# A change to a kernel

A Trainium2 kernel in raw Bass. Each change is traced through the code before it is run; then its result is given, and at the end why.

## The inputs

The reference program's inputs, by name, type and shape:

~~~text
x: float32 [8, 256, 128]
ctx_1024: float32 [8, 1601, 128]
itok_BxSx64_0_2047: int32 [8, 256, 64]
L0_xattn_Wq: float32 [128, 128]
L0_xattn_bq: float32 [128]
L0_xattn_Wkv: float32 [128, 256]
L0_xattn_bkv: float32 [256]
L0_xattn_Wo: float32 [128, 128]
L0_xattn_bo: float32 [128]
L0_ffn_w1: float32 [8, 352, 128]
L0_ffn_w2: float32 [8, 128, 352]
L0_ffn_w3: float32 [8, 352, 128]
L0_ffn_new_w1: float32 [1, 352, 128]
L0_ffn_new_w2: float32 [1, 128, 352]
L0_ffn_new_w3: float32 [1, 352, 128]
L0_ffn_gate_weight: float32 [8, 128]
L0_ffn_new_gate_weight: float32 [1, 128]
L0_ffn_gate_bias: float32 [1]
L1_xattn_W_q: float32 [128, 128]
L1_xattn_W_kv_down: float32 [128, 128]
L1_xattn_W_kv_up: float32 [256, 128]
L1_xattn_W_out: float32 [128, 128]
L1_ffn_gate_w: float32 [8, 128]
L1_ffn_w_gate: float32 [8, 128, 176]
L1_ffn_w_up: float32 [8, 128, 176]
L1_ffn_w_down: float32 [8, 176, 128]
L1_ffn_sw_gate: float32 [128, 176]
L1_ffn_sw_up: float32 [128, 176]
L1_ffn_sw_down: float32 [176, 128]
L1_ffn_shared_gate_w: float32 [1, 128]
~~~

## The kernel

This version passes the check below. Parts that the changes do not touch are left out, as marked.

~~~python
import numpy as np
import concourse.bass as bass
from concourse import mybir
from contextlib import ExitStack
P = 128
NB, NQ, D = 8, 256, 128
NS = NQ // P
NK = 1601
NK1 = 256
NIDX = 64
H, HD = 16, 8
NP = H // 2
SLOT = 64
KC = (NK + P - 1) // P
KLAST = NK - (KC - 1) * P
# ... lines 16 to 24 left out
NE = 9
I0, I1 = 352, 176
F0, F1 = NE * I0, NE * I1
NC0, NC1 = (F0 + P - 1) // P, (F1 + P - 1) // P
NEG = -1e30
CWP = 32
CWR = 2 * CWP + NE
NPS = 6
# ... lines 33 to 38 stand in the diff
def build(nc, x, ctx_in, itok, Wq, bq, Wkv, bkv, Wo, bo, w1, w2, w3, nw1, nw2, nw3, gw, ngw, gb,
          Wq1, Wd1, Wu1, Wout1, gw1, wg, wu, wd, swg, swu, swd, sgw, out):
    f32, bf16, i32, u32 = mybir.dt.float32, mybir.dt.bfloat16, mybir.dt.int32, mybir.dt.uint32
    ALU, ACT, AX = mybir.AluOpType, mybir.ActivationFunctionType, mybir.AxisListType.X
    k_parts = nc.dram_tensor("k_parts", [3, P, NK], bf16, kind="Internal").ap()
    k1_parts = nc.dram_tensor("k1_parts", [3, P, NK1], bf16, kind="Internal").ap()
    with ExitStack() as es:
        def sb(name, shape, dt=f32):
            return es.enter_context(nc.sbuf_tensor(name, shape, dt))
# ... lines 48 to 54 left out
        gb_bc = sb("gb_bc", [P, NE])
        gT = [sb("gT0", [P, NE]), sb("gT1", [P, NE])]
        gT_nat = [sb("g_nat0", [NE, P]), sb("g_nat1", [NE, P])]
        w1T, w3T, w2T = sb("w1T", [P, F0]), sb("w3T", [P, F0]), sb("w2T", [P, NC0, D])
        wg_sb, wu_sb, wd_sb = sb("wg_sb", [P, F1]), sb("wu_sb", [P, F1]), sb("wd_sb", [P, NC1, D])
        sel = [sb("sel0", [CWR, F0], bf16), sb("sel1", [CWR, F1], bf16)]
# ... lines 61 to 66 left out
        xn, xnT = sb("xn", [P, NS, D]), sb("xnT", [P, NQ])
        stats, mv = sb("stats", [P, NS, 6]), sb("mv", [P, NS, 2])
        veps, rstd, neg_half = (sb(n, [P, NS, 1]) for n in ("veps", "rstd", "neg_half"))
        big = sb("big", [P, 8192])
        onehot = big[:, :].bitcast(bf16).rearrange("p (q r) -> p q r", r=P)
        kf, kres = big[:, 0:NK], big[:, 1602:1602 + NK]
        kpart = [big[:, 3204 + 802 * t:3204 + 802 * (t + 1)].bitcast(bf16)[:, 0:NK] for t in range(3)]
        w1_nat = big[:, 0:NC0 * P].rearrange("p (c d) -> p c d", d=P)
        w3_nat = big[:, 4096:4096 + NC0 * P].rearrange("p (c d) -> p c d", d=P)
        kst = sb("kst", [P, NP, NK + 1], bf16)
        w2_nat = kst[:, :, :].rearrange("p a k -> p (a k)").bitcast(f32)[:, 0:F0]
        k1st = sb("k1st", [P, NP, NK1], bf16)
        vaug, v1aug = sb("vaug", [P, KC, H, V1]), sb("v1aug", [P, KC1, H, V1])
        ctx_sb, ctxT = sb("ctx_sb", [P, KC, D]), sb("ctxT", [P, NK])
        cT = sb("cT", [P, NK1])
        kpart1 = [sb(f"kpart1_{t}", [P, NK1], bf16)[:, :] for t in range(3)]
        qs, qres = sb("qs", [P, NS, H, HD]), sb("qres", [P, NS, H, HD])
# ... lines 84 to 90 stand in the diff
        kf1, kres1 = probs[:, 2, 0:NK1], probs[:, 2, NK1:2 * NK1]
        oT = sb("oT", [P, NQ])
        raw = sb("raw", [P, NS, H, V1])
        att, attT = sb("att", [P, NS, H, HD]), sb("attT", [P, NQ])
# ... lines 95 to 98 left out
        cntT = sb("cntT", [P, KC1, NQ])
        maskT, maskq = sb("maskT", [P, KC1, NQ], bf16), sb("maskq", [P, NS, NK1], bf16)
        lz, le, ls = sb("lz", [P, NS, NE]), sb("le", [P, NS, NE]), sb("ls", [P, NS, NE])
        lneg, lsum, lrec = sb("lneg", [P, NS]), sb("lsum", [P, NS]), sb("lrec", [P, NS])
        top, topi, topf = sb("top", [P, NS, 8]), sb("topi", [P, NS, 8], u32), sb("topf", [P, NS, 8])
        wden, wrec, wtop = sb("wden", [P, NS]), sb("wrec", [P, NS]), sb("wtop", [P, NS, 2])
# ... lines 105 to 111 stand in the diff
        ob = psum("ob", 512)
        quarter = [a0[:, 0:512], a0[:, 512:1024], a1[:, 0:512], a1[:, 512:1024]]
        gu_bank = quarter[0:3]
        cb_bank = bs[0:2]
# ... lines 116 to 121 left out
        def sem(name):
            s = es.enter_context(nc.semaphore(name))
            if first_sem[0] is None:
                first_sem[0] = s.num
            last_sem[0] = s.num
            return s
        last_sem = [None]
        ctx_in_s, x_in, idx_in, kst_in, k1st_in = (sem(n) for n in ("ctx_in", "x_in", "idx_in", "kst_in", "k1st_in"))
        kw_done, kw1_done = sem("kw_done"), sem("kw1_done")
# ... lines 131 to 137 stand in the diff
        mulv, mulp = sem("mulv"), sem("mulp")
        idxf_ready, idxT_psum, idxt_ready, qres_ready, onehot_ready, onehotv_ready, cnt_psum, cnt_ready, maskq_psum, maskq_ready = (
            sem(n) for n in ("idxf_ready", "idxT_psum", "idxt_ready", "qres_ready", "onehot_ready", "onehotv_ready", "cnt_psum", "cnt_ready", "maskq_psum", "maskq_ready"))
        gate_psum, lz_ready, le_ready, cwp_ready, cwT_psum, cwT_ready = (
            [sem(f"{n}{k}") for k in range(2)] for n in ("gate_psum", "lz_ready", "le_ready", "cwp_ready", "cwT_psum", "cwT_ready"))
        gu_ready, th_ready, gt_done, hu_done, cb_ready, hid_ready, down_done = (
            [sem(f"{n}{k}") for k in range(2)] for n in ("gu_ready", "th_ready", "gt_done", "hu_done", "cb_ready", "hid_ready", "down_done"))
        ctxT_psum, ctxT_ready, side_psum, side_act = (sem(n) for n in ("ctxT_psum", "ctxT_ready", "side_psum", "side_act"))
        side1_psum, side1_act = sem("side1_psum"), sem("side1_act")
        kp_ready, kres_ready, kp1_ready, kres1_ready = sem("kp_ready"), sem("kres_ready"), sem("kp1_ready"), sem("kres1_ready")
        dve_step, pool_step, act_step = sem("dve_step"), sem("pool_step"), sem("act_step")
        w_in, w2_in, stage_psum, stage_dve, stage_act, const_ready, pre_dve, kst_one, pre_bv, pre_psum, pre_bo, sel_zero, sel_part, sel_done = (
            sem(n) for n in ("w_in", "w2_in", "stage_psum", "stage_dve", "stage_act", "const_ready", "pre_dve", "kst_one", "pre_bv", "pre_psum", "pre_bo", "sel_zero", "sel_part", "sel_done"))
        xo_free = sem("xo_free")
        met = sem("met")
        round_sems = range(first_sem[0], last_sem[0] + 1)
        go = [sem(f"go{k}") for k in range(4)]
        out_stored = sem("out_stored")
# ... lines 156 to 159 left out
        class Steps:
# ... lines 161 to 167 left out
            def link(self, ins):
                self.do(ins)
                self.wait()
        block = es.enter_context(nc.Block())
        w1b = [(w1T, w1_nat), (w3T, w3_nat)]
        stages = []
        for dst, nat in w1b:
            for c in range(0, NC0, 4):
                src = [nat[0:rows(k, F0), k, :] for k in range(c, min(c + 4, NC0))]
                width = sum(rows(k, F0) for k in range(c, min(c + 4, NC0)))
                stages.append((dst[:, c * P:c * P + width], src))
        for c in range(0, NC0 - 1, 4):
            stages.append((w2T[:, c:c + 4, :].rearrange("p c d -> p (c d)"), [w2_nat[:, k * P:(k + 1) * P] for k in range(c, c + 4)]))
        stages.append((w2T[0:rows(NC0 - 1, F0), NC0 - 1, :], [w2_nat[:, (NC0 - 1) * P:F0]]))
# ... lines 182 to 187 left out
        def _(sp):
# ... lines 189 to 191 left out
            def load_ctx(b):
                sp.dma_start(ctx_sb[:, 0:KC - 1, :],
                             ctx_in[b, 0:(KC - 1) * P, :].rearrange("a (c p) d -> p (a c) d", p=P)).then_inc(ctx_in_s, 16)
                sp.dma_start(ctx_sb[0:KLAST, KC - 1, :],
                             ctx_in[b, (KC - 1) * P:NK, :].rearrange("a k d -> (a k) d")).then_inc(ctx_in_s, 16)
            def spread(parts, scratch, dst, done, filled, ready):
                for t in range(3):
                    sp.wait_ge(ready, t + 1)
                    sp.dma_start(scratch[t], parts[t]).then_inc(done, 16)
                    sp.wait_ge(done, 16 * (t + 1))
                    src = scratch[t].rearrange("(a h d) k -> h d a k", h=2, d=HD)
                    for hh in range(2):
                        for term in range(NT):
                            if KPART[term] == t:
                                r = SLOT * hh + HD * term
                                sp.dma_start(dst[r:r + HD, :, 0:src.shape[3]], src[hh]).then_inc(filled, 16)
# ... lines 208 to 238 left out
            sp.wait_ge(kst_one, 2)
            spread(kpart, k_parts, kst, kw_done, kst_in, kp_ready)
            spread(kpart1, k1_parts, k1st, kw1_done, k1st_in, kp1_ready)
# ... lines 242 to 254 left out
            with sp.Fori(0, NB) as i:
# ... lines 256 to 264 left out
                spread(kpart, k_parts, kst, kw_done, kst_in, kp_ready)
                sp.wait_ge(att_done, 2)
                spread(kpart1, k1_parts, k1st, kw1_done, k1st_in, kp1_ready)
                sp.wait_ge(x_ready, 4)
# ... lines 269 to 275 stand in the diff
        START, LEAD, LAG = 10, 12, 3
        fills0 = [("q", 0)]
        for x in range(NX):
            p, c = divmod(x, KC)
# ... lines 280 to 282 left out
            if c == Q_AT and p + 1 < NP:
                fills0.append(("q", p + 1))
        fills0.append(("c", NP - 1))
        fills1 = [("q", 0)]
        for p in range(NP):
            fills1 += [("e", 2 * p), ("e", 2 * p + 1)]
            if p + 1 < NP:
                fills1.append(("q", p + 1))
            if p >= 2:
                fills1.append(("c", p - 2))
# ... lines 293 to 298 stand in the diff
            return probs[:, x % NPS, :].rearrange("p (h q) -> p h q", h=2)
        @block.tensor
        def _(pe):
# ... lines 302 to 311 left out
            def all_queries(n, layer):
                pe.wait_ge(qst_ready, n)
                for half in range(2):
                    for k in range(8):
                        p, s = divmod(half * 8 + k, NS)
                        m = pe.transpose(all_bank[layer][half][:, k * P:(k + 1) * P],
                                         qst[:, s, 2 * p:2 * p + 2, :].rearrange("p h r -> p (h r)"), identb[:, :])
                    m.then_inc(all_psum, 1)
            def index_T():
                pe.wait_ge(idxf_ready, 1)
                pe.transpose(quarter[3][:, NQ:NQ + P], idx_f[:, :, :].rearrange("p s k -> p (s k)"), ident[:, :]).then_inc(idxT_psum, 1)
# ... lines 323 to 335 left out
            def attend_out(layer, w):
                pe.wait_ge(atT_ready, layer + 1)
# ... lines 338 to 356 stand in the diff
                for s in range(NS):
                    m = pe.matmul(bs[e % 3][:, s * 2 * V1:(s + 1) * 2 * V1], oT[:, s * P:(s + 1) * P], comb[:, :],
                                  start=True, stop=True)
                m.then_inc(b_rdy, 1)
            def scores(x):
                e = fill0["e", x]
                p, c = divmod(x, KC)
                kn = rows(c, NK)
# ... lines 365 to 368 left out
                pe.matmul(bs[e % 3][0:kn, :], kst[:, p, c * P:c * P + kn], qb[:, p % 2, :, :].rearrange("p h q -> p (h q)"),
                          start=True, stop=True).then_inc(b_ready, 1)
            def weigh(g):
                p, j = divmod(g, NG)
                last = min(2 * j + 1, KC - 1)
                pe.wait_ge(b_read, fill0["e", KC * p + last] + 1)
                if j == 0 and p >= 1:
                    pe.wait_ge(oT_ready, p)
                for c in range(2 * j, last + 1):
                    kn = rows(c, NK)
                    for hh in range(2):
                        q = QD * (2 * hh + c % 2)
                        m = pe.matmul(ob[q:q + V1, 0:NQ], vaug[0:kn, c, 2 * p + hh, :],
                                      probs[0:kn, (KC * p + c) % NPS, hh * NQ:(hh + 1) * NQ],
                                      start=(j == 0), stop=(c + 2 >= KC), skip_group_check=True, tile_position=(0, q))
# ... lines 384 to 394 stand in the diff
                        pair_queries(n, fill0[kind, n], m_ready, b_ready, b_read)
                    elif kind == "c":
                        if n == NP - 1:
                            for g in range(weighed[0], NP * NG):
                                weigh(g)
# ... lines 400 to 408 stand in the diff
                pe.drain().then_inc(att_done, 1)
            def context_T(g, read, n):
                if g == 0:
                    pe.wait_ge(ctx_in_s, 32)
                    pe.wait_ge(read, n)
                for c in range(4 * g, min(4 * g + 4, KC)):
                    kn = rows(c, NK)
                    m = pe.transpose(quarter[g][:, (c % 4) * P:(c % 4) * P + kn], ctx_sb[0:kn, c, :], ident[0:kn, 0:kn])
                m.then_inc(ctxT_psum, 1)
            def count(q0, q1):
                if q0 == 0:
                    pe.wait_ge(onehot_ready, NP)
                    pe.wait_ge(onehotv_ready, NP)
# ... lines 422 to 429 left out
            def mask_T():
                pe.wait_ge(x_ready, 2)
                for n in range(NS * KC1):
                    s, c = divmod(n, KC1)
                    m = pe.transpose(ob[:, :].bitcast(bf16)[:, n * P:(n + 1) * P], maskT[:, c, s * P:(s + 1) * P], identb[:, :])
                m.then_inc(maskq_psum, 1)
            def attention1():
                pe.wait_ge(maskq_ready, 1)
                pe.wait_ge(side_act, 8)
                def max_pair(p):
                    bank = (a0, a1)[p % 2]
# ... lines 441 to 444 left out
                    for hh in range(2):
                        o = SLOT * hh
                        cols = bank[:, hh * 512:(hh + 1) * 512].rearrange("p (s k) -> p s k", s=NS)
                        for s in range(NS):
                            pe.matmul(cols[:, s, :], identb[:, :], maskq[:, s, :], start=True, stop=False)
                            m = pe.matmul(cols[:, s, :], qa[o:o + SLOT, p, s, :], k1st[o:o + SLOT, p, :], start=False, stop=True)
# ... lines 451 to 475 left out
                for kind, n in fills1:
# ... lines 477 to 482 left out
                    elif kind == "e":
                        scores1(n)
                        if n % 2 == 1 and n // 2 + 3 < NP:
                            max_pair(n // 2 + 3)
                        if n == NX1 - 1:
                            weigh1(NP - 2)
                    else:
                        if n == NP - 1:
                            weigh1(NP - 1)
                        combine(n, fill1[kind, n], oT1_ready, b1_ready, b1_read)
                pe.drain().then_inc(att_done, 1)
            def next_keys(g):
# ... lines 495 to 498 left out
                n = min(MMAX, NK - g * MMAX)
                pe.matmul(side_bank[g % 2][:, 0:n], wkv_sb[:, 0:D], ctxT[:, g * MMAX:g * MMAX + n],
                          start=True, stop=True).then_inc(side_psum, 1)
            def next_values(g0, g1):
                for g in range(g0, g1):
                    pe.wait_ge(side_act, g + 3)
                    for c in range(4 * g, min(4 * g + 4, KC)):
                        kn = rows(c, NK)
# ... lines 507 to 512 left out
            def next_keys1():
                pe.wait_ge(side1_act, 1)
                pe.matmul(side_bank[1][:, 0:NK1], wu1T[:, 0:D], cT[:, :], start=True, stop=True).then_inc(side1_psum, 1)
                for c in range(KC1):
                    m = pe.matmul(side_bank[0][:, c * P:(c + 1) * P], cT[:, c * P:(c + 1) * P], wu1T[:, D:2 * D], start=True, stop=True)
# ... lines 518 to 524 stand in the diff
                m.then_inc(gate_psum[l], 1)
                if l == 0:
                    count(COUNT[3], P)
                def gate_up(c):
                    if c >= 3:
                        pe.wait_ge(hu_done[l], c - 2)
                    n = rows(c, ftot)
                    pe.matmul(gu_bank[c % 3][0:n, 0:NQ], wga[:, c * P:c * P + n], xnT[:, :], start=True, stop=True)
                    pe.matmul(gu_bank[c % 3][0:n, NQ:2 * NQ], wua[:, c * P:c * P + n], xnT[:, :], start=True, stop=True).then_inc(gu_ready[l], 1)
                def weights(c):
                    if c >= 2:
                        pe.wait_ge(hid_ready[l], c - 1)
                    n = rows(c, ftot)
                    pe.matmul(cb_bank[c % 2][0:n, 0:NQ], sel[l][:, c * P:c * P + n], cwT[:, :], start=True, stop=True).then_inc(cb_ready[l], 1)
                def down(c):
                    pe.wait_ge(hid_ready[l], c + 1)
                    n = rows(c, ftot)
                    for s in range(NS):
                        m = pe.matmul(ob[:, s * P:(s + 1) * P], hid[0:n, c % 4, s * P:(s + 1) * P], wda[0:n, c, :],
                                      start=(c == 0 and s == 0), stop=(c == nch - 1), skip_group_check=True)
                    m.then_inc(down_done[l], 1)
                if l == 0:
                    next_keys(0)
                else:
                    next_latent1()
# ... lines 550 to 581 stand in the diff
            for g, (dst, srcs) in enumerate(stages):
                if g >= 4:
                    pe.wait_ge((stage_dve, stage_act)[g % 2], (g - 4) // 2 + 1)
# ... lines 585 to 589 left out
                m.then_inc(stage_psum, 1)
            for k in range(2):
                pe.wait_ge((stage_dve, stage_act)[k], (len(stages) + 1 - k) // 2)
# ... lines 593 to 595 left out
            for g in range(4):
                context_T(g, stage_dve, 1)
# ... lines 598 to 631 left out
        def _(act):
            steps = Steps(act, act_step)
            def copy(o, i):
                return act.activation(o, i, ACT.Copy)
            def all_queries(n, layer):
                for half in range(2):
                    act.wait_ge(all_psum, n + half + 1)
                    copy(qa[:, 4 * half:4 * half + 4, :, :].rearrange("p a s q -> p (a s q)"), all_bank[layer][half]).then_inc(all_read, 1)
            def pair_queries(p, e, b_rdy, b_rd):
                act.wait_ge(b_rdy, e + 1)
                act.activation(qb[0:SLOT, p % 2, 0, :], bsb[e % 3][0:SLOT, 0:NQ], ACT.Copy)
                copy(qb[SLOT:P, p % 2, 1, :], bsb[e % 3][SLOT:P, 0:NQ]).then_inc(b_rd, 1)
            def evacuate(p, pv, o_rdy, count):
                act.wait_ge(pv, count)
                copy(oT[:, :], ob[:, 0:NQ]).then_inc(o_rdy, 1)
# ... lines 647 to 650 left out
            def attention0():
                for kind, n in fills0:
# ... lines 653 to 659 left out
                    else:
# ... lines 661 to 665 left out
                        act.activation(probs[0:kn, n % NPS, :], bs[e % 3][0:kn, :], ACT.Exp).then_inc(b_read, 1)
                        if c == O_AT and p >= 1:
                            evacuate(p - 1, pv_done, oT_ready, NG * p)
            def attention1():
                all_queries(0, 1)
                for kind, n in fills1:
# ... lines 672 to 678 left out
                    else:
# ... lines 680 to 682 left out
                        act.activation(probs[:, n % NPS, :], bs[e % 3][:, :], ACT.Exp).then_inc(b1_read, 1)
                        if n % 2 == 0 and n >= 4:
                            evacuate(n // 2 - 2, pv1_done, oT1_ready, n // 2 - 1)
            def next_keys(g):
                n = min(MMAX, NK - g * MMAX)
                act.wait_ge(side_psum, g + 1)
                act.activation(kf[:, g * MMAX:g * MMAX + n], side_bank[g % 2][:, 0:n], ACT.Identity,
                               bias=bk_col[:, 0:1]).then_inc(side_act, 1)
            def key_part(g):
                n = min(MMAX, NK - g * MMAX)
                act.wait_ge(side_act, g + 1)
                m = copy(kpart[0][:, g * MMAX:g * MMAX + n], kf[:, g * MMAX:g * MMAX + n])
                if g == 3:
                    m.then_inc(kp_ready, 1)
            def next_values():
                for g in range(4):
                    act.wait_ge(side_psum, g + 5)
                    nc_ = min(4, KC - 4 * g)
                    kn = rows(4 * g, NK)
                    copy(vaug[0:kn, 4 * g:4 * g + nc_, :, 0:HD],
                         side_bank[g % 2][0:kn, 0:nc_ * P].rearrange("p (c h d) -> p c h d", c=nc_, h=H)).then_inc(side_act, 1)
            def next_keys1():
                act.wait_ge(side1_psum, 1)
                copy(cT[:, :], side_bank[0][:, 0:NK1]).then_inc(side1_act, 1)
                act.wait_ge(side1_psum, 2)
                copy(kf1, side_bank[1][:, 0:NK1]).then_inc(side1_act, 1)
                act.wait_ge(side1_act, 2)
                copy(kpart1[0], kf1).then_inc(kp1_ready, 1)
                act.wait_ge(side1_psum, 3)
                copy(v1aug[:, :, :, 0:HD], side_bank[0][:, 0:NK1].rearrange("p (c h d) -> p c h d", c=KC1, h=H)).then_inc(side1_act, 1)
            def experts(l):
                nch, ftot = ((NC0, F0), (NC1, F1))[l]
                act.wait_ge(lz_ready[l], 1)
                act.activation(le[:, :, :], lz[:, :, :], ACT.Exp).then_inc(le_ready[l], 1)
# ... lines 717 to 720 left out
                for c in range(nch):
# ... lines 722 to 724 left out
                        act.wait_ge(gt_done[l], c - 2)
                    act.activation(th[0:n, c % 3, :], gu_bank[c % 3][0:n, 0:NQ], ACT.Tanh, scale=0.5).then_inc(th_ready[l], 1)
                    if l == 0 and 4 <= c < 7:
# ... lines 728 to 742 stand in the diff
                next_keys(g)
            for g in range(4):
                key_part(g)
# ... lines 746 to 759 left out
        def _(dve):
            def norm_stats(src, st):
# ... lines 762 to 767 left out
                dve.tensor_scalar(veps[:, :, :], mv[:, :, 1:2], EPS, None, ALU.add).then_inc(mv_ready, 1)
            def norm_apply(n, src):
                dve.wait_ge(rstd_ready, n)
                for s in range(NS):
                    m = dve.tensor_scalar(xn[:, s, :], src[:, s, :], mv[:, s, 0:1], rstd[:, s, :], ALU.subtract, ALU.mult)
                m.then_inc(ln_ready, 1)
            def norm_T(n, dst, last):
                dve.wait_ge(xT_psum, n)
                if last:
                    dve.wait_ge(idxT_psum, 1)
                    dve.tensor_copy(idx_t[:, :], quarter[3][:, NQ:NQ + P]).then_inc(idxt_ready, 1)
                dve.tensor_copy(dst, norm_bank[not last][:, 0:NQ]).then_inc(xT_ready, 1)
# ... lines 780 to 787 left out
            def scale_queries(n, layer, st):
                st.do(dve.memset(qst[:, :, :, KROWS:MROWS], 0.0))
                dve.wait_ge(q_psum, n)
                if layer == 0:
                    st.link(dve.scalar_tensor_tensor(out=qs[:, :, :, :].rearrange("p s h d -> p s (h d)"),
                                                     in0=q_bank[0][:, 0:NQ].rearrange("p (s n) -> p s n", s=NS), scalar=SCALE,
                                                     in1=bqs[:, :].unsqueeze(1).to_broadcast([P, NS, D]),
                                                     op0=ALU.mult, op1=ALU.add))
                else:
                    st.link(dve.tensor_scalar(qs[:, :, :, :], q_bank[1][:, 0:NQ].rearrange("p (s h d) -> p s h d", s=NS, h=H),
                                              SCALE, None, ALU.mult))
            def high_parts(st):
                st.link(dve.tensor_copy(qst[:, :, :, 0:8], qs[:, :, :, :]))
                return dve.tensor_tensor(qres[:, :, :, :], qs[:, :, :, :], qst[:, :, :, 0:8], ALU.subtract)
            def low_parts(st):
                st.link(dve.tensor_copy(qst[:, :, :, 8:16], qres[:, :, :, :]))
# ... lines 804 to 806 left out
            def attend_out(layer, xin, xout, st):
                dve.wait_ge((b_read, b1_read)[layer], (len(fills0), len(fills1))[layer])
                st.link(dve.reciprocal(rec[:, :, :], raw[:, :, :, HD]))
                dve.tensor_tensor(att[:, :, :, :], raw[:, :, :, 0:HD], rec[:, :, :].unsqueeze(3).to_broadcast([P, NS, H, HD]),
                                  ALU.mult).then_inc(at_ready, 1)
                dve.wait_ge(atT_psum, layer + 1)
                dve.tensor_copy(attT[:, :], quarter[0][:, 0:NQ]).then_inc(atT_ready, 1)
                dve.wait_ge(o_psum, layer + 1)
                dve.tensor_tensor(xout[:, :, :], quarter[2][:, 0:NQ].rearrange("p (s d) -> p s d", s=NS), xin[:, :, :],
                                  ALU.add).then_inc(x_ready, 1)
# ... lines 817 to 842 stand in the diff
                    if p < NP:
                        dve.wait_ge(pair_ready, p + 1)
                        dve.tensor_reduce(mx1[:, p, :, :].rearrange("p h s -> p (h s)"), (a0, a1)[p % 2][:, :].rearrange("p (n k) -> p n k", k=NK1),
                                          AX, ALU.max, negate=True).then_inc(pair_read, 1)
                    if p >= 2:
                        x = KC1 * (p - 2)
# ... lines 849 to 868 stand in the diff
                    st.link(dve.tensor_scalar(lz[:, :, 8:9], le[:, :, 8:9], 1.0, None, ALU.add))
                n = (NE, 8)[l]
                for s in range(NS):
                    st.do(dve.max(top[:, s, :], ls[:, s, 0:n]))
                st.wait()
                for s in range(NS):
                    st.do(dve.max_index(topi[:, s, :], top[:, s, :], ls[:, s, 0:n]))
                st.do(dve.tensor_tensor(wden[:, :], top[:, :, 0], top[:, :, 1], ALU.add))
                st.wait()
                if l == 0:
                    st.link(dve.tensor_scalar(wden[:, :], wden[:, :], 1e-20, None, ALU.add))
# ... lines 880 to 885 stand in the diff
                st.wait()
                st.do(dve.tensor_tensor(cwr[:, :, 0:n], cw[:, :, 0:n], cw2[:, :, 0:n], ALU.add))
                if l == 1:
                    st.do(dve.reciprocal(cwr[:, :, 8:9], lz[:, :, 8:9]))
                st.wait()
                st.link(dve.tensor_scalar(cw[:, :, :], cwr[:, :, :], 0.5, None, ALU.mult))
                st.link(dve.tensor_copy(cwp[:, :, 0:NE], cw[:, :, :]))
                st.link(dve.tensor_tensor(cwr[:, :, :], cw[:, :, :], cwp[:, :, 0:NE], ALU.subtract))
                st.link(dve.tensor_copy(cwp[:, :, CWP:CWP + NE], cwr[:, :, :]))
                dve.tensor_tensor(cwp[:, :, 2 * CWP:2 * CWP + NE], cwr[:, :, :], cwp[:, :, CWP:CWP + NE], ALU.subtract).then_inc(cwp_ready[l], 1)
            def next_context():
                for g in range(4):
                    n = min(MMAX, NK - g * MMAX)
                    dve.wait_ge(ctxT_psum, g + 1)
                    dve.tensor_copy(ctxT[:, g * MMAX:g * MMAX + n], quarter[g][:, 0:n]).then_inc(ctxT_ready, 1)
            def take_counts(st):
                dve.wait_ge(cnt_psum, 1)
                for s in range(NS):
                    st.do(dve.tensor_copy(cntT[:, :, s * P:(s + 1) * P].rearrange("p c q -> p q c"),
                                          cnt_bank[s][:, 0:P * KC1].rearrange("p (q c) -> p q c", c=KC1)))
                st.wait()
# ... lines 907 to 946 stand in the diff
                if l == 1:
                    dve.wait_ge(xo_free, 1)
                dve.tensor_tensor(xout[:, :, :], ob[:, 0:NQ].rearrange("p (s d) -> p s d", s=NS), xin[:, :, :], ALU.add).then_inc(x_ready, 1)
                dve.wait_ge(x_ready, 2 * l + 2)
            st = Steps(dve, dve_step)
            for l in range(2):
                dve.memset(sel[l][:, :], 0.0).then_inc(sel_zero, 1)
            for g, (dst, srcs) in enumerate(stages):
                if g % 2 == 0:
# ... lines 956 to 964 stand in the diff
            dve.memset(qst[:, :, :, :], 0.0).then_inc(pre_dve, 1)
            dve.memset(cwp[:, :, :], 0.0).then_inc(pre_dve, 1)
# ... lines 967 to 972 left out
            st.do(dve.tensor_scalar(bqs[:, :], bqs[:, :], SCALE, None, ALU.mult))
            next_context()
            dve.wait_ge(pre_psum, 1)
            dve.tensor_tensor(bo_bc[:, :], bs[0][:, 0:D], bo_bc[:, :], ALU.add).then_inc(pre_bo, 1)
            dve.wait_ge(x_in, 16)
# ... lines 978 to 983 stand in the diff
            with dve.Fori(0, NB):
                st = Steps(dve, dve_step)
# ... lines 986 to 992 left out
                st.link(high_parts(st))
# ... lines 994 to 1000 left out
        def _(pool):
# ... lines 1002 to 1004 left out
            def next_x():
# ... lines 1006 to 1008 left out
                st.link(pool.tensor_tensor(x0b[:, :, :], xs[0][:, :, :], bo_bc[:, :].unsqueeze(1).to_broadcast([P, NS, D]), ALU.add))
            def next_indices():
                pool.wait_ge(idxt_ready, 1)
                st.link(pool.tensor_scalar(idx_hi[:, :], idx_t[:, :], float(P), None, ALU.is_ge))
                st.link(pool.tensor_copy(idx_c[:, :, 1], idx_hi[:, :]))
                st.link(pool.tensor_scalar(idx_c[:, :, 0], idx_t[:, :], float(P), None, ALU.is_lt))
                st.link(pool.tensor_scalar(idx_hi[:, :], idx_hi[:, :], float(P), None, ALU.mult))
                st.link(pool.tensor_tensor(idx_lo[:, :], idx_t[:, :], idx_hi[:, :], ALU.subtract))
            def low_parts():
                pool.wait_ge(qres_ready, 1)
                st.link(pool.tensor_copy(qst[:, :, :, 8:16], qres[:, :, :, :]))
                st.link(pool.tensor_tensor(qst[:, :, :, 16:24], qres[:, :, :, :], qst[:, :, :, 8:16], ALU.subtract))
                st.link(pool.tensor_copy(qst[:, :, :, 24:40], qst[:, :, :, 0:16]))
                pool.tensor_copy(qst[:, :, :, 40:48], qst[:, :, :, 0:8]).then_inc(qst_ready, 1)
            def max_parts(src, p, ready, st):
                def col(t):
                    return qst[:, :, 2 * p:2 * p + 2, KROWS + t]
                st.link(pool.tensor_copy(col(0), src))
                st.link(pool.tensor_tensor(nmr[:, :, :], src, col(0), ALU.subtract))
                st.link(pool.tensor_copy(col(1), nmr[:, :, :]))
                pool.tensor_tensor(col(2), nmr[:, :, :], col(1), ALU.subtract).then_inc(ready, 1)
                pool.wait_ge(ready, p + 1)
            def attention0(st):
                for p in range(NP):
                    pool.wait_ge(nm_ready, p + 1)
# ... lines 1034 to 1037 left out
            def attention1(st):
                for p in range(NP + 1):
# ... lines 1040 to 1042 left out
                    if p >= 1:
                        x = KC1 * (p - 1) + 1
                        pool.wait_ge(b1_read, fill1["e", x] + 1)
                        pool.tensor_tensor(pair_rows(x), pair_rows(x), cntT[:, 1, :].unsqueeze(1).to_broadcast([P, 2, NQ]),
                                           ALU.mult).then_inc(mulp, 1)
            def split(src, res, parts, ready, res_ready):
                pool.wait_ge(ready, 1)
                pool.tensor_tensor(res, src, parts[0], ALU.subtract).then_inc(res_ready, 1)
                pool.wait_ge(res_ready, 1)
                pool.tensor_copy(parts[1], res).then_inc(ready, 1)
                pool.wait_ge(ready, 2)
                pool.tensor_tensor(parts[2], res, parts[1], ALU.subtract).then_inc(ready, 1)
# ... lines 1055 to 1075 left out
            for l, width, ftot in ((0, I0, F0), (1, I1, F1)):
# ... lines 1077 to 1081 left out
                pool.affine_select(out=part, in_=part, compare_op=ALU.is_ge, fill=0.0, base=width - 1,
                                   pattern=[[-1, ftot]], channel_multiplier=width).then_inc(sel_part, 1)
                pool.wait_ge(sel_part, l + 1)
# ... lines 1085 to 1125 left out
~~~

## The check

Each version is built for the chip and then run in the instruction-level simulator with its race detector on. The run must end, and the outputs must be finite and agree with the reference within bounds. A version can fail by a data race, a semaphore race, a deadlock, NaN or inf, wrong values, a read of memory that it has not written, or a refusal by the build. The simulator fills memory that was never written with NaN and refuses most reads of bytes that still belong to an earlier tile.

## Change 1, to the kernel above

~~~diff
--- before.py
+++ after.py
@@ -33,6 +33,7 @@
 NHV = 6
 QD = 32
 TWO_ONES = float(np.array([1.0, 1.0], np.float32).view(np.uint16)[1::2].copy().view(np.float32)[0])
+NM = 4
 MMAX = 512
 def rows(c, total):
     return min(P, total - c * P)
@@ -84,7 +85,7 @@
         qst = sb("qst", [P, NS, H, SLOT], bf16)
         qa = sb("qa", [P, NP, NS, P], bf16)
         qb = sb("qb", [P, 2, 2, NQ], bf16)
-        mx = sb("mx", [P, 2, NS, 2, 2])
+        mx = sb("mx", [P, 2, NS, 2, NM])
         mx1 = sb("mx1", [P, NP, 2, NS])
         nm, nmr = sb("nm", [P, 2, NS, 2]), sb("nmr", [P, NS, 2])
         probs = sb("probs", [P, NPS, 512])
@@ -105,7 +106,8 @@
         cw, cw2, cwr = sb("cw", [P, NS, NE]), sb("cw2", [P, NS, NE]), sb("cwr", [P, NS, NE])
         cwp = sb("cwp", [P, NS, CWR], bf16)
         cwT = sb("cwT", [CWR, NQ], bf16)
-        th, gt, hu = (big[:, 5632 + 768 * k:5632 + 768 * (k + 1)].rearrange("p (n q) -> p n q", q=NQ) for k in range(3))
+        th, gt = (big[:, 5632 + 768 * k:5632 + 768 * (k + 1)].rearrange("p (n q) -> p n q", q=NQ) for k in range(2))
+        hu = probs[:, 3:6, :].rearrange("p a (b q) -> p (a b) q", b=2)
         hid = probs[:, 0:2, :].rearrange("p a (b q) -> p (a b) q", b=2)
         a0, a1 = psum("a0", 1024), psum("a1", 1024)
         bs = [psum(f"b{k}", 512) for k in range(3)]
@@ -131,7 +133,7 @@
         mv_ready, rstd_ready, ln_ready, xT_psum, xT_ready = (sem(n) for n in ("mv_ready", "rstd_ready", "ln_ready", "xT_psum", "xT_ready"))
         q_psum, qst_ready, all_psum, all_read = (sem(n) for n in ("q_psum", "qst_ready", "all_psum", "all_read"))
         at_ready, atT_psum, atT_ready, o_psum, x_ready = (sem(n) for n in ("at_ready", "atT_psum", "atT_ready", "o_psum", "x_ready"))
-        half_ready, half_read, nm_ready, m_ready = sem("half_ready"), sem("half_read"), sem("nm_ready"), sem("m_ready")
+        part_ready, part_read, nm_ready, m_ready = sem("part_ready"), sem("part_read"), sem("nm_ready"), sem("m_ready")
         b_ready, b_read, pv_done, oT_ready, att_done = (sem(n) for n in ("b_ready", "b_read", "pv_done", "oT_ready", "att_done"))
         pair_ready, pair_read, m1_ready = sem("pair_ready"), sem("pair_read"), sem("m1_ready")
         b1_ready, b1_read, pv1_done, oT1_ready = (sem(n) for n in ("b1_ready", "b1_read", "pv1_done", "oT1_ready"))
@@ -269,7 +271,8 @@
                 sp.dma_start(out[bass.ds(i, 1)].rearrange("a (s p) d -> p (a s) d", p=P), xs[4][:, :, :]).then_inc(out_stored, 16)
                 close()
             sp.wait_ge(out_stored, 16)
-        NH0 = NP * 2 * NS * 2
+        NH0 = NP * NS * NM
+        PARTS = NS * NM
         NG = (KC + 1) // 2
         NX, NX1 = NP * KC, NP * KC1
         Q_AT, O_AT, C_AT = KC - 3, 1, 5
@@ -293,6 +296,8 @@
         fills1 += [("c", NP - 2), ("c", NP - 1)]
         COUNT = (20, 36, 96, 108)
         fill0, fill1 = ({f: n for n, f in enumerate(fills)} for fills in (fills0, fills1))
+        def weighted(c):
+            return max(0, min(c, 2 * (c - 3) + 1))
         def group(x):
             return NG * (x // KC) + x % KC // 2
         def pair_rows(x):
@@ -338,19 +343,17 @@
                 for s in range(NS):
                     m = pe.matmul(quarter[2][:, s * P:(s + 1) * P], attT[:, s * P:(s + 1) * P], w, start=True, stop=True)
                 m.then_inc(o_psum, 1)
-            def max_half(k):
-                u, half = divmod(k, 2)
-                p, r = divmod(u, 4)
-                hh, s = divmod(r, 2)
-                o = SLOT * hh
+            def max_part(k):
+                u, j = divmod(k, NM)
+                p, s = divmod(u, NS)
                 if k >= 2:
-                    pe.wait_ge(half_read, k - 1)
-                bank = (a0, a1)[half]
-                for k0 in range(0, 1024, MMAX):
-                    n = min(MMAX, NK - half * 1024 - k0)
-                    m = pe.matmul(bank[:, k0:k0 + n], qa[o:o + SLOT, p, s, :],
-                                  kst[o:o + SLOT, p, half * 1024 + k0:half * 1024 + k0 + n], start=True, stop=True)
-                m.then_inc(half_ready, 1)
+                    pe.wait_ge(part_read, k - 1)
+                n = min(MMAX, NK - j * MMAX)
+                for hh in range(2):
+                    o = SLOT * hh
+                    m = pe.matmul((a0, a1)[k % 2][:, hh * MMAX:hh * MMAX + n], qa[o:o + SLOT, p, s, :],
+                                  kst[o:o + SLOT, p, j * MMAX:j * MMAX + n], start=True, stop=True)
+                m.then_inc(part_ready, 1)
             def combine(p, e, o_rdy, b_rdy, b_rd):
                 pe.wait_ge(o_rdy, p + 1)
                 pe.wait_ge(b_rd, e - 2)
@@ -384,11 +387,11 @@
                 m.then_inc(pv_done, 1)
             def attention0():
                 done = [0]
-                def halves(upto):
+                def parts(upto):
                     while done[0] < min(upto, NH0):
-                        max_half(done[0])
+                        max_part(done[0])
                         done[0] += 1
-                halves(START)
+                parts(START)
                 weighed = [0]
                 for kind, n in fills0:
                     if kind == "q":
@@ -400,9 +403,9 @@
                         combine(n, fill0[kind, n], oT_ready, b_ready, b_read)
                     else:
                         scores(n)
-                        halves(min(START + (n + 1) * (8 + LEAD - START) // KC, LEAD + (n + 1) * 8 // KC))
+                        parts(min(START + (n + 1) * (PARTS + LEAD - START) // KC, LEAD + (n + 1) * PARTS // KC))
                         if KC * (NP - 1) + 4 <= n < KC * (NP - 1) + 8:
-                            context_T(n - KC * (NP - 1) - 4, half_read, NH0)
+                            context_T(n - KC * (NP - 1) - 4, part_read, NH0)
                         if n >= LAG and group(n - LAG + 1) > group(n - LAG):
                             weigh(weighed[0])
                             weighed[0] += 1
@@ -518,7 +521,6 @@
                 m.then_inc(side1_psum, 1)
             def experts(l):
                 wga, wua, wda, nch, ftot = ((w1T, w3T, w2T, NC0, F0), (wg_sb, wu_sb, wd_sb, NC1, F1))[l]
-                lag = 3
                 pe.wait_ge(xT_ready, 2 * l + 1)
                 for s in range(NS):
                     m = pe.matmul(bs[0][:, s * NE:(s + 1) * NE], xnT[:, s * P:(s + 1) * P], gT[l][:, :], start=True, stop=True)
@@ -550,32 +552,33 @@
                 gate_up(0)
                 if l == 1:
                     next_keys1()
-                gate_up(1)
-                gate_up(2)
+                for c in range(1, 4):
+                    gate_up(c)
                 pe.wait_ge(cwp_ready[l], 1)
                 for s in range(NS):
                     m = pe.transpose(bsb[0][0:CWR, s * P:(s + 1) * P], cwp[:, s, :], identb[:, :])
                 m.then_inc(cwT_psum[l], 1)
                 pe.wait_ge(cwT_ready[l], 1)
-                weights(0)
                 if l == 0:
                     pe.wait_ge(cnt_ready, 1)
-                weights(1)
-                for c in range(3, nch + lag):
+                for k in range(weighted(3)):
+                    weights(k)
+                for c in range(4, nch + 3):
                     if c < nch:
                         gate_up(c)
-                    if 2 <= c - 1 < nch:
-                        weights(c - 1)
-                    down(c - lag)
+                    for k in range(min(weighted(c - 1), nch), min(weighted(c), nch)):
+                        weights(k)
+                    for k in range(min(weighted(c - 3), nch), min(weighted(c - 2), nch)):
+                        down(k)
                     if l == 0 and 4 <= c < 7:
                         next_keys(c - 3)
-                    if l == 1 and c == 6:
+                    if l == 1 and c == 7:
                         pe.wait_ge(side1_act, 3)
                         norm_T(4, True)
                         index_T()
-                    if l == 1 and c == 8:
+                    if l == 1 and c == 9:
                         project(4, attT, wq_sb[:, :], True)
-                    if l == 1 and c == 14:
+                    if l == 1 and c == nch + 2:
                         all_queries(2, 0)
             pe.wait_ge(const_ready, 2)
             pe.wait_ge(w_in, 16 * 16)
@@ -728,15 +731,15 @@
                         next_keys(c - 3)
                     if l == 0 and 5 <= c < 9:
                         key_part(c - 5)
+            for l in range(2):
+                act.wait_ge(sel_part, l + 1)
+                for t in (1, 2):
+                    copy(sel[l][CWP * t:CWP * t + NE, :], sel[l][0:NE, :]).then_inc(sel_done, 1)
             for g, (dst, srcs) in enumerate(stages):
                 if g % 2 == 1:
                     act.wait_ge(stage_psum, g + 1)
                     np_, w = dst.shape
                     copy(dst, quarter[g % 4][0:np_, 0:w]).then_inc(stage_act, 1)
-            for l in range(2):
-                act.wait_ge(sel_part, l + 1)
-                for t in (1, 2):
-                    copy(sel[l][CWP * t:CWP * t + NE, :], sel[l][0:NE, :]).then_inc(sel_done, 1)
             act.wait_ge(w2_in, 16 * 15)
             act.wait_ge(stage_psum, len(stages))
             for g in range(4):
@@ -817,26 +820,26 @@
                 dve.wait_ge(x_ready, 2 * layer + 1)
             def attention0():
                 def join(p):
-                    dve.wait_ge(half_read, 8 * (p + 1))
+                    dve.wait_ge(part_read, PARTS * (p + 1))
                     if p >= 2:
                         dve.wait_ge(m_ready, p - 1)
-                    dve.tensor_tensor(nm[:, p % 2, :, :], mx[:, p % 2, :, :, 0], mx[:, p % 2, :, :, 1], ALU.min).then_inc(nm_ready, 1)
+                    dve.tensor_reduce(nm[:, p % 2, :, :].rearrange("p s h -> p (s h)"), mx[:, p % 2, :, :, :].rearrange("p s h j -> p (s h) j"),
+                                      AX, ALU.min).then_inc(nm_ready, 1)
                 for k in range(NH0):
-                    u, half = divmod(k, 2)
-                    p, r = divmod(u, 4)
-                    hh, s = divmod(r, 2)
-                    dve.wait_ge(half_ready, k + 1)
-                    if k % 8 == 0 and p >= 2:
+                    u, j = divmod(k, NM)
+                    p, s = divmod(u, NS)
+                    dve.wait_ge(part_ready, k + 1)
+                    if k % PARTS == 0 and p >= 2:
                         dve.wait_ge(nm_ready, p - 1)
-                    n = min(1024, NK - half * 1024)
-                    dve.tensor_reduce(mx[:, p % 2, s, hh, half:half + 1], (a0, a1)[half][:, 0:n], AX, ALU.max,
-                                      negate=True).then_inc(half_read, 1)
-                    if k % 8 == 7:
+                    n = min(MMAX, NK - j * MMAX)
+                    dve.tensor_reduce(mx[:, p % 2, s, :, j], (a0, a1)[k % 2][:, :].rearrange("p (h k) -> p h k", h=2)[:, :, 0:n], AX, ALU.max,
+                                      negate=True).then_inc(part_read, 1)
+                    if k % PARTS == PARTS - 1:
                         join(p)
-                    if k % 8 < NHV:
-                        q = 16 * p + k % 8
+                    if k % PARTS < NHV:
+                        q = 16 * p + k % PARTS
                         m = dve.tensor_scalar(onehot[:, q, :], iotab[:, :], idx_lo[:, q:q + 1], None, ALU.is_equal)
-                        if k % 8 == NHV - 1:
+                        if k % PARTS == NHV - 1:
                             m.then_inc(onehotv_ready, 1)
             def attention1(st):
                 for p in range(NP + 2):
@@ -849,20 +852,22 @@
                         dve.wait_ge(b1_read, fill1["e", x] + 1)
                         dve.tensor_tensor(pair_rows(x), pair_rows(x), cntT[:, 0, :].unsqueeze(1).to_broadcast([P, 2, NQ]),
                                           ALU.mult).then_inc(mulv, 1)
-            def routing(l, st):
+            def gate_logits(l, st):
                 dve.wait_ge(gate_psum[l], 1)
                 g = bs[0][:, 0:NS * NE].rearrange("p (s e) -> p s e", s=NS)
                 if l == 0:
                     st.link(dve.tensor_tensor(ls[:, :, :], g, gb_bc[:, :].unsqueeze(1).to_broadcast([P, NS, NE]), ALU.add))
                     dve.tensor_scalar(lz[:, :, :], ls[:, :, :], -1.0, None, ALU.mult).then_inc(lz_ready[l], 1)
-                    dve.wait_ge(le_ready[l], 1)
-                    st.link(dve.tensor_scalar(lz[:, :, :], le[:, :, :], 1.0, None, ALU.add))
-                    st.link(dve.reciprocal(ls[:, :, :], lz[:, :, :]))
                 else:
                     st.link(dve.tensor_reduce(lneg[:, :], g[:, :, 0:8], AX, ALU.max, negate=True))
                     dve.tensor_tensor(lz[:, :, 0:8], g[:, :, 0:8], lneg[:, :].unsqueeze(2).to_broadcast([P, NS, 8]), ALU.add)
                     dve.tensor_scalar(lz[:, :, 8:9], g[:, :, 8:9], -1.0, None, ALU.mult).then_inc(lz_ready[l], 1)
-                    dve.wait_ge(le_ready[l], 1)
+            def top_two(l, st):
+                dve.wait_ge(le_ready[l], 1)
+                if l == 0:
+                    st.link(dve.tensor_scalar(lz[:, :, :], le[:, :, :], 1.0, None, ALU.add))
+                    st.link(dve.reciprocal(ls[:, :, :], lz[:, :, :]))
+                else:
                     st.link(dve.tensor_reduce(lsum[:, :], le[:, :, 0:8], AX, ALU.add))
                     st.link(dve.reciprocal(lrec[:, :], lsum[:, :]))
                     st.link(dve.tensor_tensor(ls[:, :, 0:8], le[:, :, 0:8], lrec[:, :].unsqueeze(2).to_broadcast([P, NS, 8]), ALU.mult))
@@ -880,6 +885,8 @@
                 st.do(dve.tensor_copy(topf[:, :, :], topi[:, :, :]))
                 st.link(dve.reciprocal(wrec[:, :], wden[:, :]))
                 st.link(dve.tensor_tensor(wtop[:, :, :], top[:, :, 0:2], wrec[:, :].unsqueeze(2).to_broadcast([P, NS, 2]), ALU.mult))
+            def combine_weights(l, st):
+                n = (NE, 8)[l]
                 for s in range(NS):
                     st.do(dve.tensor_scalar(cw[:, s, 0:n], iota_f[:, 0:n], topf[:, s, 0:1], wtop[:, s, 0:1], ALU.is_equal, ALU.mult))
                     st.do(dve.tensor_scalar(cw2[:, s, 0:n], iota_f[:, 0:n], topf[:, s, 1:2], wtop[:, s, 1:2], ALU.is_equal, ALU.mult))
@@ -907,40 +914,44 @@
                 dve.tensor_scalar(maskT[:, :, :], cntT[:, :, :], 0.0, NEG, ALU.is_equal, ALU.mult).then_inc(cnt_ready, 1)
             def experts(l, xin, xout, st):
                 nch, ftot = ((NC0, F0), (NC1, F1))[l]
-                routing(l, st)
-                if l == 0:
-                    take_counts(st)
+                gate_logits(l, st)
                 def hidden(c):
                     n = rows(c, ftot)
                     dve.wait_ge(hu_done[l], c + 1)
                     dve.wait_ge(cb_ready[l], c + 1)
                     if c >= 4:
                         dve.wait_ge(down_done[l], c - 3)
-                    dve.tensor_tensor(hid[0:n, c % 4, :], hu[0:n, c % 3, :], cb_bank[c % 2][0:n, 0:NQ], ALU.mult).then_inc(hid_ready[l], 1)
+                    dve.tensor_tensor(hid[0:n, c % 4, :], hu[0:n, c % 6, :], cb_bank[c % 2][0:n, 0:NQ], ALU.mult).then_inc(hid_ready[l], 1)
                 for c in range(nch):
                     n = rows(c, ftot)
                     g = gu_bank[c % 3]
                     dve.wait_ge(th_ready[l], c + 1)
                     dve.scalar_tensor_tensor(out=gt[0:n, c % 3, :], in0=th[0:n, c % 3, :], scalar=1.0, in1=g[0:n, 0:NQ],
                                              op0=ALU.add, op1=ALU.mult).then_inc(gt_done[l], 1)
-                    if c == 0:
+                    if c == 3:
                         dve.wait_ge(cwT_psum[l], 1)
                         dve.tensor_copy(cwT[:, :], bsb[0][0:CWR, 0:NQ]).then_inc(cwT_ready[l], 1)
-                    if c >= 1:
-                        hidden(c - 1)
+                    for k in range(weighted(c - 1), weighted(c)):
+                        hidden(k)
                     dve.wait_ge(gt_done[l], c + 1)
-                    dve.tensor_tensor(hu[0:n, c % 3, :], gt[0:n, c % 3, :], g[0:n, NQ:2 * NQ], ALU.mult).then_inc(hu_done[l], 1)
+                    dve.tensor_tensor(hu[0:n, c % 6, :], gt[0:n, c % 3, :], g[0:n, NQ:2 * NQ], ALU.mult).then_inc(hu_done[l], 1)
+                    if c == 0:
+                        top_two(l, st)
+                    if c == 1:
+                        combine_weights(l, st)
+                    if c == 2 and l == 0:
+                        take_counts(st)
                     if l == 1:
-                        if c == 1:
+                        if c == 4:
                             dve.wait_ge(x_in, 16)
                             norm_stats(xs[0], st)
-                        if c == 3:
+                        if c == 5:
                             norm_apply(4, xs[0])
-                        if c == 5:
+                        if c == 7:
                             norm_T(4, attT[:, :], True)
-                        if c == 8:
+                        if c == 9:
                             scale_queries(2, 0, st)
-                        if c == 9:
+                        if c == 10:
                             high_parts(st).then_inc(qres_ready, 1)
                 hidden(nch - 1)
                 dve.wait_ge(down_done[l], nch)
@@ -956,9 +967,6 @@
                     dve.wait_ge(stage_psum, g + 1)
                     np_, w = dst.shape
                     dve.tensor_copy(dst, quarter[g % 4][0:np_, 0:w]).then_inc(stage_dve, 1)
-            dve.wait_ge(stage_psum, len(stages))
-            dve.memset(kst[:, :, :].rearrange("p a k -> p (a k)").bitcast(f32), TWO_ONES).then_inc(kst_one, 1)
-            dve.memset(k1st[:, :, :].rearrange("p a k -> p (a k)").bitcast(f32), TWO_ONES).then_inc(kst_one, 1)
             dve.memset(gb_bc[:, 0:8], 0.0).then_inc(pre_dve, 1)
             dve.memset(vaug[:, :, :, HD:V1], 1.0).then_inc(pre_dve, 1)
             dve.memset(v1aug[:, :, :, HD:V1], 1.0).then_inc(pre_dve, 1)
@@ -978,6 +986,9 @@
             norm_stats(xs[0], st)
             norm_apply(1, xs[0])
             norm_T(1, attT[:, :], True)
+            dve.wait_ge(stage_psum, len(stages))
+            dve.memset(kst[:, :, :].rearrange("p a k -> p (a k)").bitcast(f32), TWO_ONES).then_inc(kst_one, 1)
+            dve.memset(k1st[:, :, :].rearrange("p a k -> p (a k)").bitcast(f32), TWO_ONES).then_inc(kst_one, 1)
             scale_queries(1, 0, st)
             high_parts(st).then_inc(qres_ready, 1)
             meet(dve, 2)
~~~

### Trace

**Step 1, the hunks.**
- `NM = 4`; `mx` grows from 16 to 32 floats per partition.
- `hu` moves from `big` to `probs[:, 3:6, :]`, with six slots of 256 columns.
- `half_*` semaphores become `part_*`; `NH0` is redefined; `PARTS` and `weighted(c)` are new.
- `max_half` becomes `max_part` (banks of `a0`, `a1`); `context_T` now waits on `part_read`.
- PE `experts`: four `gate_up` calls come first, `weights` and `down` follow `weighted`, and the layer-1 side work moves.
- ACT: the `sel` copies move ahead of the stage copies.
- DVE `attention0`: a two-segment reduce, then a `tensor_reduce` with min.
- DVE: `routing` splits into `gate_logits`, `top_two`, `combine_weights`; `take_counts` moves to c == 2; `hu` is indexed by `c % 6`.
- DVE start: the `kst` and `k1st` memsets move after `norm_T(1)`.

**Step 2, max parts, numbers.** `NH0` = 8·2·4 = 64 and `PARTS` = 8, the same totals as before. For k = 0: u = 0, j = 0, p = 0, s = 0, n = 512. For k = 3: j = 3, n = 1601 − 1536 = 65. For k = 37: u = 9, j = 1, p = 4, s = 1, bank `a1`. For k = 63: p = 7, s = 1, j = 3. Each part issues two matmuls with K = 64, at row starts 0 and 64, into columns 0 and 512. Those are different 2 KiB banks, so the two row tiles never share a bank; the Trainium skill makes sharing one at the same time an error. The increment sits on the second matmul only; the skill states that matmuls complete in program order, so it covers the first.

**Step 3, reuse of `a0` and `a1`.** Part k waits `part_read >= k - 1`, which means part k − 2 has been reduced, and that part used the same bank pair. The reduce reads `[P, 2, n]` and writes `mx[:, p % 2, s, :, j]`, two elements per partition; the shapes agree. For j = 3 only 65 columns of each segment are read, all freshly written.

**Step 4, `join`.** It waits `part_read >= 8(p+1)` and reduces four negated maxima by min into `(s h)` order, matching `nm`. All 32 elements of the two slots are written before being read: s 0–1, h 0–1, j 0–3. A new pair p overwrites slot p % 2 after `nm_ready >= p - 1`, so join p − 2 has finished. A minimum of negated maxima is the negated maximum, so the value is right. `context_T` waits 64 reads; at n = 95 the bound is min(10 + 73, 12 + 59) = 71, so all 64 parts were issued earlier.

**Step 5, `weighted` by hand.** c = 0, 1, 2 give 0; 3 gives 1; 4 gives 3; 5 gives 5; 6 gives 6; afterwards c. DVE therefore runs `hidden(0)` at c = 3, hidden 1 and 2 at c = 4, 3 and 4 at c = 5, 5 at c = 6, then c − 1. The last `hidden(nch - 1)` stands after the loop, so each is done once.

**Step 6, can the expert loop deadlock?** PE issues `gate_up(0..3)`; `gate_up(3)` needs `hu_done` 1, given by DVE at c = 0 before `top_two`. PE then waits `cwp_ready`, given at DVE c = 1, which needs only gate_up(1). DVE at c = 2 takes the counts. At c = 3 it waits `cwT_psum`, already issued behind gate_up(3). PE then issues `weights(0)`, so `hidden(0)` runs.

At PE c = 4, weights(2) waits `hid_ready` 1: given. At c = 5, weights(4) waits 3, from DVE c = 4, which needs gate_up(4) and weights(2): both issued. Then down(0) runs. hidden(4) at DVE c = 5 needs `down_done` 1: issued at PE c = 5. At PE c = 6, weights(5) waits 4, then down(1) and down(2). In steady state PE trip c does gate_up(c), weights(c − 1), down(c − 3). The last trip, c = nch + 2, does down(nch − 1). No wait looks forward.

ACT in layer 0 runs `next_keys(c - 3)` after tanh c, and PE reaches its own `next_keys(1)` after waits that need only tanh 3. No cycle closes there.

**Step 7, slots.** `hu(6)` reuses slot 0, read by `hidden(0)` three trips earlier; `hidden` waits `hu_done >= c + 1`. `hid` takes `probs` rows 0–1, `kf1` and `kres1` row 2, `hu` rows 3–5: disjoint. Earlier readers of rows 3–5 include the `weigh` matmuls, and DVE reaches `experts` only after `x_ready`, behind the attention output. Later writers are the next attention's Exp, behind `hid_ready`, `down_done` and `x_ready`. `gt` may overlap one-hot queries 100–111, but `count(COUNT[3], P)` is ahead of `gate_up(0)` on PE and DVE waits on tanh.

**Step 8, `take_counts` later.** `cnt_bank` is not printed. Earlier, `gate_up(0..2)`, `next_keys(0)` and the transposes into `bsb[0]` could all precede `cnt_ready`. The added earlier write is `gate_up(3)`, into `quarter[0]`, the same bank as gate_up(0). weights(0) and weights(1) both follow `cnt_ready`.

**Step 9, routing split.** `gate_logits` finishes reading `bs[0]` before `lz_ready`, and `cwp_ready` comes later, so the transposes overwrite no live logits. `topf` and `wtop` end in linked steps before `combine_weights`. `cwp` of layer 0 was transposed before DVE passed its `cwT_psum` wait.

**Step 10, layer-1 side work.** DVE: stats at c = 4, apply at 5, `norm_T` at 7, scale at 9, high parts at 10. PE: transposes at c = 7, project at 9, `all_queries` at 15. DVE c = 7 needs PE c = 7, and PE project at 9 needs `xT_ready` from DVE c = 7. DVE c = 9 needs gate_up(9), issued ahead of project. `all_queries` at 15 follows down(12), so every gate and weight bank has been read. 15 is the last trip of `range(4, 16)`, so it does run.

**Step 11, ACT `sel` copies first.** They wait `sel_part >= l + 1`, given by Pool, fed by the DVE memsets at the head of its stream. Does Pool wait on a stage copy first? Lines 1055–1075 and 1077–1081 are left out; nothing printed says so. The start partitions 32 and 64 are unchanged.

**Step 12, moved memsets.** `w2_nat` sits in `kst`; `dve.wait_ge(stage_psum, len(stages))` moved with the memset, so the transposes have read it. SP waits `kst_one` 2 ahead of both spreads. DVE now first needs `x_in`, `xT_psum` and `idxT_psum`. If SP issued the x or index load after that wait, the start would hang; lines 208–238 and 242–254 are left out, and no printed line puts the load there. PE and ACT show no `kst_one` wait.

**Step 13, weighing.** No printed line gives a fault. `mx` grows by 64 bytes. The riskiest new access is `hu` in `probs`, closed by `x_ready` before and `hid_ready` with `down_done` after; the remaining doubt is SP's and Pool's unseen start order. The forecast is a pass.

Verdict before the run: it passes the check (chance of passing: 82 in 100).

### Result

The version passed the check.

## Why change 1 passed

A near version deadlocked:

~~~text
DeadlockException: Deadlock detected!
simulate(): machine quiescent with 57 timeline(s) still parked — deadlock:
  core 0 I-1663: parked on SemWait { wait: SyncWait { sync_type: semaphore, id: 171, ant_name: Some("hid_ready0"), wait_mode: sem_ge_imm, wait_value: Some(25), wait_reg: None }, receive_overhead_ns: 29 }
  core 0 I-200: parked on SemWait { wait: SyncWait { sync_type: semaphore, id: 129, ant_name: Some("att_done"), wait_mode: sem_ge_imm, wait_value: Some(2), wait_reg: None }, receive_overhead_ns: 0 }
[cut]
~~~

From that version to this one:

~~~diff
--- before.py
+++ after.py
@@ -562,4 +562,6 @@
                 if l == 0:
                     pe.wait_ge(cnt_ready, 1)
+                for k in range(weighted(3)):
+                    weights(k)
                 for c in range(4, nch + 3):
                     if c < nch:
~~~

The near version broke at the start of the expert loop. `weighted(c)` is 0 for c = 0 to 2, then 1, 3, 5, 6. The PE loop begins at c = 4 and issues only `weights(k)` from `weighted(3)` = 1 upward. So `for k in range(weighted(3)): weights(k)` is the only place that issues `weights(0)`.

The near version lacks those two lines. In layer 0, `NC0` is 25, so weights 1 to 24 raise `cb_ready[0]` 24 times. The waits in `hidden` go by count, so those of `hidden(0)` to `hidden(23)`, for 1 to 24, pass, and `hidden(0)` runs on the signal of `weights(1)`. `hidden(24)` waits `cb_ready[l]` for 25 and is never satisfied. `hid_ready[0]` stops at 24, and PE's `down(24)` waits for 25, which matches the printed wait on `hid_ready0` with `wait_value: Some(25)`. The DVE wait is in the cut part, so its place is likely, not printed. The printed `att_done` wait for 2 is likely a follower: layer 1 attention is not reached.

The rule comes from the code: where each increment adds 1, a counting wait needs as many increments as its value. In this version all 25 weights are issued, and each `hidden(c)` has its own signal.

The trace in hindsight. The forecast was right. Steps 5 and 6 decided it: `weighted` was tabulated and the start was walked with "PE then issues `weights(0)`, so `hidden(0)` runs", which is exactly what the near version lacks. The trace did not total the `cb_ready` increments, but that walk plus its steady state of one weight per trip gives 25.



Steps 8, 11 and 12 rested on left-out lines: where `cnt_bank` lies, what Pool waits for before `sel_part`, and where SP loads x and the indices relative to `kst_one`. The pass settles these for the simulator; on a chip they are not run.

To carry over. When a loop's work is rescheduled through a cumulative table such as `weighted`, check that the prologue covers the indices below the loop's first range, and that the increments of each counting semaphore reach its last wait value.
